# A change to a kernel

A Trainium2 kernel in Tile. Each change is traced through the code before it is run; then its result is given, and at the end why.

## The inputs

From the reference program:

~~~python
kernel_name = 'mk_gnn_ffn_d2_gnn_r16_6a7632'
~~~

The reference program's inputs, by name, type and shape:

~~~text
x: float32 [3125, 256]
src: int32 [50000]
dst: int32 [50000]
L0_gnn_W: float32 [256, 512]
L0_gnn_b: float32 [256]
L0_ffn_Wg: float32 [8, 256]
L0_ffn_bg: float32 [8]
L0_ffn_W1: float32 [8, 1024, 256]
L0_ffn_b1: float32 [8, 1024]
L0_ffn_W2: float32 [8, 256, 1024]
L0_ffn_b2: float32 [8, 256]
L1_gnn_W1: float32 [256, 256]
L1_gnn_W2: float32 [256, 256]
L1_gnn_b: float32 [256]
L1_ffn_router_w: float32 [8, 256]
L1_ffn_w1: float32 [8, 256, 256]
L1_ffn_b1: float32 [8, 256]
L1_ffn_w2: float32 [8, 256, 256]
L1_ffn_b2: float32 [8, 256]
~~~

## The kernel

This version passes the check below. Parts that the changes do not touch are left out, as marked.

~~~python
from contextlib import ExitStack
import concourse.bass as bass
import concourse.tile as tile
from concourse import mybir
from concourse.masks import make_identity
from concourse._compat import with_exitstack
F32 = mybir.dt.float32
F16 = mybir.dt.float16
BF16 = mybir.dt.bfloat16
I32 = mybir.dt.int32
AF = mybir.ActivationFunctionType
OP = mybir.AluOpType
AX = mybir.AxisListType
P = 128
D = 256
N = 3125
T = (N + P - 1) // P
LAST = N - (T - 1) * P
E = 50000
LA = 1
CD = (E + P - 1) // P
GE = 31
GP = GE + 1
NG = (CD + GE - 1) // GE
GC = 20
NK = (E + T * (P - 1)) // P
KC = 416
NE = 8
H = 1024
HC = H // P
KD = D // P
EPS = 1e-5
assert NK <= KC
S = 256
SH = S // P
HALVES = ((0, 13), (13, T))
SETS = 16
ALL = 20
NL = ALL * SH
def tokens(h):
    t0, t1 = HALVES[h]
    return min(t1 * P, N) - t0 * P
# ... lines 43 to 45 left out
GW = (T * GT + P - 1) // P
# ... lines 47 to 49 left out
def groups(n, size, first=0):
    return [(a, min(a + size, n)) for a in range(first, n, size)]
def broadcast_rows(ap, n):
    return bass.AP(tensor=ap.tensor, offset=ap.offset, ap=[[0, P], [1, n]])
@with_exitstack
def gnn_ffn_kernel(ctx: ExitStack, tc: tile.TileContext, x, src_a, src_d, dst_d, dst_row,
# ... lines 56 to 59 left out
    const = ctx.enter_context(tc.tile_pool(name="const", bufs=1))
    keep = ctx.enter_context(tc.tile_pool(name="keep", bufs=1))
    small = ctx.enter_context(tc.tile_pool(name="small", bufs=2))
    psum = ctx.enter_context(tc.tile_pool(name="psum", bufs=2, space=PSUM))
    dram = ctx.enter_context(tc.tile_pool(name="dram", bufs=1, space=bass.MemoryType.DRAM))
    def bank(shape, dtype, tag, bufs=2):
        return psum.tile(shape, dtype, tag=tag, name=tag, bufs=bufs)
# ... lines 67 to 85 left out
    iota_b = const.tile([P, P], BF16)
# ... lines 87 to 91 left out
    before = const.tile([P, NE, NE], BF16)
# ... lines 93 to 123 left out
    fconst = of_first.enter_context(tc.tile_pool(name="fconst", bufs=1, side="right", reuse_waits="tile"))
# ... lines 125 to 138 left out
    rWt = const.tile([P, KD, NE], F32)
# ... lines 140 to 145 left out
    with tc.tile_pool(name="edges", bufs=2) as ep:
# ... lines 147 to 162 left out
        qb = ep.tile([P, NG, GP], BF16, bufs=1)
# ... lines 164 to 214 left out
        last = ep.tile([P, T], F32, bufs=1)
# ... lines 216 to 219 left out
        group = ep.tile([P, T], I32, bufs=1)
# ... lines 221 to 245 left out
    def first_layer(gp, t0, t1):
        ts_ = list(range(t0, t1))
        pick = gp.tile([P, 5, P], F32, name="pick")
        for t in ts_:
            er = gp.tile([P, 2, P], F32, name="er", bufs=6)
            nc.gpsimd.indirect_dma_start(
                out=er.rearrange("p i l -> p (i l)"), out_offset=None, in_=etab.rearrange("c i l -> c (i l)"),
                in_offset=bass.IndirectOffsetOnAxis(ap=chunk[:, t:t + 1], axis=0))
            nc.vector.scalar_tensor_tensor(pick[:, t - t0, :], er[:, 0, :], node[:, t:t + 1], er[:, 1, :],
                                           OP.is_equal, OP.mult)
        pmax = gp.tile([P, 5], F32, name="pmax")
# ... lines 257 to 259 left out
        near = gp.tile([P, 5, D], F32, name="near")
        for t in ts_:
            nc.gpsimd.indirect_dma_start(
                out=near[:, t - t0, :], out_offset=None, in_=x,
                in_offset=bass.IndirectOffsetOnAxis(ap=nbr[:, t:t + 1], axis=0))
# ... lines 265 to 267 left out
        for t in ts_:
            xn = gp.tile([P, 2, D], F32, name="xn2")
            normed(xn[:, 0, :], X[:, t, :], mv, t - t0)
            normed(xn[:, 1, :], near[:, t - t0, :], mg, t - t0)
            pt = bank([P, 2 * KD, P], F32, "tr")
            for k in range(2 * KD):
                nc.tensor.transpose(pt[:, k, :], xn[:, k // KD, (k % KD) * P:(k % KD + 1) * P], ident)
            hT = gp.tile([P, 2 * KD, P], F32, name="hT4")
            nc.scalar.copy(hT, pt)
            po = bank([P, D], F32, "y")
            for k in range(2 * KD):
                nc.tensor.matmul(po, hT[:, k, :], gWt[:, k, :], start=(k == 0), stop=(k == 2 * KD - 1))
            nc.gpsimd.tensor_add(X[:, t, :], X[:, t, :], gbt)
            nc.vector.tensor_add(X[:, t, :], X[:, t, :], po)
    def top2(tp, n, score, score_exp, comb, best, sel):
        shape = [P, n, NE, NE]
        mine = score[:, :, :, None].to_broadcast(shape)
        other = score[:, :, None, :].to_broadcast(shape)
# ... lines 286 to 296 stand in the diff
        total = tp.tile([P, n], F32, name="top_total")
        nc.vector.tensor_reduce(total, comb, AX.X, OP.add)
        nc.vector.tensor_scalar(total, total, 1e-12, None, OP.max)
# ... lines 300 to 308 stand in the diff
    def route_steps(r, rp, h, pl, bias, softmax_first, layer):
        t0, t1 = HALVES[h]
        n = t1 - t0
        score = rp.tile([P, n, NE], F32, name="score")
        if bias is None:
            nc.vector.tensor_copy(score, pl)
        else:
            nc.vector.tensor_tensor(score, pl, bias[:, None, :].to_broadcast([P, n, NE]), OP.add)
        high = rp.tile([P, n], F32, name="high")
        nc.vector.tensor_reduce(high, score, AX.X, OP.max)
        ex = rp.tile([P, n, NE], F32, name="ex")
        nc.vector.tensor_tensor(ex, score, high[:, :, None].to_broadcast([P, n, NE]), OP.subtract)
        nc.scalar.activation(ex, ex, AF.Exp)
        comb = rp.tile([P, n, NE], F32, name="comb")
        best = rp.tile([P, n, NE], F32, name="best")
        sel = rp.tile([P, n, NE], F32, name="sel")
        if softmax_first:
            total = rp.tile([P, n], F32, name="total")
# ... lines 327 to 342 stand in the diff
        yield
        yield
        count = rp.tile([P, NE * n], F32, name="count")
        nc.vector.tensor_copy(count, pp[:, 1].rearrange("p e t -> p (e t)"))
        upto = rp.tile([P, NE, n], F32, name="upto")
        flat = upto.rearrange("p e t -> p (e t)")
        nc.vector.tensor_tensor_scan(flat, ones_f[:, 0:1].to_broadcast([P, NE * n]), count, 0.0,
                                     OP.mult, OP.add)
        yield
        ends = upto[:, :, n - 1]
# ... lines 353 to 357 left out
        nc.vector.tensor_scalar(manyi, many, float(S - 1), None, OP.add)
        nc.vector.tensor_scalar(manyi, manyi, S.bit_length() - 1, None, OP.arith_shift_right)
        sets = rp.tile([P, NE], F32, name="sets")
        nc.vector.tensor_copy(sets, manyi)
        yield
        last = rp.tile([P, NE], F32, name="last")
        nc.vector.tensor_tensor_scan(last, ones_f[:, :NE], sets, 0.0, OP.mult, OP.add)
        r.over = keep.tile([1, 1], F32, tag=f"over{layer}{h}", name="over")
        nc.vector.tensor_scalar(r.over, last[0:1, NE - 1:], -float(SETS), 0.0, OP.add, OP.max)
        yield
        shift = rp.tile([P, NE], F32, name="shift")
        nc.vector.tensor_sub(shift, last, sets)
        nc.vector.tensor_scalar(shift, shift, float(S), None, OP.mult)
        nc.vector.tensor_sub(shift[:, 1:], shift[:, 1:], ends[:, :NE - 1])
        yield
        place = rp.tile([P, NE, n], F32, name="place")
        nc.vector.tensor_sub(place.rearrange("p e t -> p (e t)"), flat, count)
        nc.vector.tensor_add(place, place, pp[:, 0])
        nc.vector.tensor_add(place, place, shift[:, :, None].to_broadcast([P, NE, n]))
        yield
        past = rp.tile([1, ALL, NE], F32, name="past")
        nc.vector.tensor_tensor(past, iota_f[0:1, :ALL, None].to_broadcast([1, ALL, NE]),
                                last[0:1, None, :].to_broadcast([1, ALL, NE]), OP.is_ge)
        who = rp.tile([1, ALL], F32, name="who")
        nc.vector.tensor_reduce(who, past, AX.X, OP.add)
        r.expert = keep.tile([1, ALL], I32, tag=f"expert{layer}{h}", name="expert")
        nc.vector.tensor_scalar(r.expert, who, float(NE - 1), None, OP.min)
        yield
        one = [best, rp.tile([P, n, NE], F32, name="second")]
        nc.vector.tensor_sub(one[1], sel, best)
        at = rp.tile([P, 2, n], F32, name="at")
        r.weight = keep.tile([P, 2, n], F32, tag=f"weight{layer}{h}", name="weight")
        for i in range(2):
            yield
            got = rp.tile([P, n, NE], F32, name="got")
            nc.vector.tensor_mul(got, one[i], place.rearrange("p e t -> p t e"))
            nc.vector.tensor_reduce(at[:, i, :], got, AX.X, OP.add)
            got = rp.tile([P, n, NE], F32, name="got")
            nc.vector.tensor_mul(got, one[i], comb)
            nc.vector.tensor_reduce(r.weight[:, i, :], got, AX.X, OP.add)
# ... lines 398 to 403 stand in the diff
            nc.vector.tensor_scalar(at[:, :, n - 1], at[:, :, n - 1], away, None, OP.add)
        ati = rp.tile([P, 2, n], I32, name="ati")
        nc.vector.tensor_copy(ati, at)
        qi = rp.tile([P, 2, n], I32, name="qi")
        nc.vector.tensor_scalar(qi, ati, P - 1, None, OP.bitwise_and)
        qb = rp.tile([P, 2, n], BF16, name="qb")
        nc.vector.tensor_copy(qb, qi)
        nc.vector.tensor_scalar(qi, ati, 7, None, OP.arith_shift_right)
        cb = rp.tile([P, 2, n], BF16, name="cb")
        nc.vector.tensor_copy(cb, qi)
        cols = []
# ... lines 415 to 423 stand in the diff
            nc.vector.tensor_tensor(col[:, :, 0, :], col[:, :, 1, :],
                                    iota_b[:, 1:n + 1, None].to_broadcast([P, n, NL]), OP.mult)
            nc.vector.tensor_scalar(col[:, :, 1, :], col[:, :, 1, :], row2[:, i:i + 1], None, OP.mult)
            cols.append((lane, col))
        for _ in range(3):
            yield
        pt = bank([P, 2, NL], F32, "sa", 1)
        for i, (lane, col) in enumerate(cols):
            for t in range(n):
                nc.tensor.matmul(pt, lane[:, t, :], col[:, t], start=(i + t == 0), stop=(i + t == n))
# ... lines 434 to 436 left out
        nc.vector.tensor_scalar(low, pt[:, 1, :], -float(2 * P), None, OP.add)
        which = rp.tile([P, NL], F32, name="which")
        nc.vector.scalar_tensor_tensor(which, pt[:, 0, :], float(2 * P), low, OP.mult, OP.add)
        r.put = keep.tile([P, NL], I32, tag=f"put{layer}{h}", name="put")
        r.take = keep.tile([P, NL], I32, tag=f"take{layer}{h}", name="take")
        whole = rp.tile([P, NL], I32, name="whole")
        nc.vector.tensor_scalar(whole, which, 0.0, None, OP.max)
        nc.vector.tensor_scalar(r.take, whole, 1, None, OP.arith_shift_right)
        none = rp.tile([P, NL], F32, name="none")
        nc.vector.tensor_scalar(none, pt[:, 0, :], 0.5, float(1 << 20), OP.is_lt, OP.mult)
# ... lines 447 to 456 stand in the diff
        zero = zeros[:, None, :].to_broadcast([P, whole, D])
        tc.keep_in_program_order(
# ... lines 459 to 468 stand in the diff
                also(t, xn[:, t - t0, :])
        for a, b in groups(t1 - t0, 2):
            pt = bank([P, 2, KD, P], F32, "tr")
            for i in range(a, b):
                for k in range(KD):
                    nc.tensor.transpose(pt[:, i - a, k, :], xn[:, i, k * P:(k + 1) * P], ident)
            hT = sp.tile([P, 2, KD, P], F32, name="hT2")
            nc.scalar.copy(hT[:, :b - a], pt[:, :b - a])
            for i in range(a, b):
# ... lines 478 to 489 stand in the diff
            for b in beside:
                next(b, None)
        def expert(k):
            h, s = sets[k]
            if (h, s) not in who:
                mine = [i for g, i in sets if g == h]
                _, regs = nc.values_load_multi_w_load_instructions(
                    routed[h].expert[0:1, mine[0]:mine[-1] + 1], engines=[mybir.EngineType.SP],
                    min_val=0, max_val=NE - 1,
                    skip_runtime_bounds_check_because="a count of experts, held to NE - 1")
                who.update({(h, i): v for i, v in zip(mine, regs)})
            return bass.ds(who[h, s], 1)
        def load1(k):
            if k < len(sets):
                e = expert(k)
                w1 = fp.tile([P, KD, nh * P], F32, name="w1")
                nc.sync.dma_start(out=w1, in_=W1[e].rearrange("e (k p) h -> p (e k) h", p=P))
                bt = fp.tile([P, 1, nh], F32, name="bt", bufs=3)
                nc.sync.dma_start(out=bt, in_=b1[:, e, :])
                loaded[k] = [w1, bt]
        def load2(k):
            if k < len(sets):
                e = expert(k)
                w2 = fp.tile([P, nh, D], F32, name="w2")
                nc.sync.dma_start(out=w2, in_=W2[e].rearrange("e (c p) d -> p (e c) d", p=P))
                b2t = fp.tile([P, D], F32, name="b2t", bufs=3)
# ... lines 516 to 526 stand in the diff
                    g = fp.tile([P, D], F32, name="g", bufs=SH * ahead)
                    nc.gpsimd.indirect_dma_start(
                        out=g, out_offset=None, in_=tabs[h][0],
                        in_offset=bass.IndirectOffsetOnAxis(ap=routed[h].take[:, c:c + 1], axis=0))
                    taken[k].append(g)
                most -= 1
        def turn(k):
            if k < len(sets):
                px = bank([P, KD, S], F32, "tr")
                for j in range(SH):
                    for i in range(KD):
                        nc.tensor.transpose(px[:, i, j * P:(j + 1) * P], taken[k][j][:, i * P:(i + 1) * P], ident)
# ... lines 539 to 564 stand in the diff
                        nc.tensor.matmul(py, hid[:, c, j * P:(j + 1) * P], w2[:, c, :],
# ... lines 566 to 588 stand in the diff
                              in_=ytab[2 * (t0 - first) * P:2 * (whole - first) * P, :]
                              .rearrange("(t p i) d -> p t i d", p=P, i=2))
        if t1 == T:
            nc.sync.dma_start(out=y2[:LAST, T - 1 - t0],
                              in_=ytab[2 * (T - 1 - first) * P:, :].rearrange("(p i) d -> p i d", i=2))
        return y2
    def combine(h, weight, y2, t0, t):
        n = P if t < T - 1 else LAST
        i0 = t - HALVES[h][0]
# ... lines 598 to 606 stand in the diff
    def store(t0, t1):
        whole = min(t1, T - 1)
        if whole > t0:
            nc.sync.dma_start(out=out[t0 * P:whole * P, :].rearrange("(t p) d -> p t d", p=P),
                              in_=X[:, t0:whole, :])
        if t1 == T:
            nc.sync.dma_start(out=out[(T - 1) * P:, :], in_=X[:LAST, T - 1, :])
    atab = dram.tile([T, P, T * P], BF16, name="atab")
    itab = dram.tile([GW * P, W], F32, name="itab")
    missed = keep.tile([1, 1], F32)
    some_in = keep.tile([P, T], F32)
    qs = keep.tile([P, GW * P], BF16)
    cs = keep.tile([P, GW * P], BF16)
    def windows():
        with tc.tile_pool(name="windows", bufs=1, reuse_waits="tile") as wp:
# ... lines 622 to 625 left out
            first = wp.tile([P, GW * P], F16)
            nc.vector.tensor_copy(first, firsti.rearrange("p g l -> p (g l)"))
# ... lines 628 to 630 left out
            for j in range(nf + 1):
                if j < nf:
                    less[j] = wp.tile([P, GW * P], BF16, name="less", bufs=3)
                    nc.vector.tensor_scalar(less[j], first, ff[:, j:j + 1], None, OP.is_gt)
# ... lines 635 to 644 left out
            for g in range(GW):
                nc.gpsimd.indirect_dma_start(
                    out=win[:, g].rearrange("p i l -> p (i l)"), out_offset=None,
                    in_=wtab.rearrange("c i l -> c (i l)"),
                    in_offset=bass.IndirectOffsetOnAxis(ap=begin_i[:, g:g + 1], axis=0))
            for _ in range(12):
                yield
            group = wp.tile([P, GW], I32)
# ... lines 653 to 663 left out
            of = wp.tile([P, GW, P], I32, name="w1")
# ... lines 665 to 698 left out
        for _ in range(8):
# ... lines 700 to 710 left out
    def count_edges(hp, t0, t1):
# ... lines 712 to 725 left out
        for _ in range(4):
            yield
        for i in range(2 * t0, 2 * t1):
# ... lines 729 to 731 left out
            if i % 2 == 0:
                at = hp.tile([P, T, P], BF16, name="at")
            g0 = i % 2 * n
            for g in range(0, n, 4):
# ... lines 736 to 738 left out
                nc.scalar.copy(at[:, :, W * (g0 + g):W * (g0 + g + 4)].rearrange("p i (g w) -> p i g w", w=W),
                               pa.rearrange("p g i w -> p i g w"))
                yield
            if i % 2:
                nc.scalar.dma_start(out=atab[t], in_=at.rearrange("p i d -> p (i d)"))
    weights1 = (fW1, fb1, fW2, fb2)
    weights2 = (mw1, mb1, mw2, mb2)
    tabs1 = [tables(h, 1) for h in range(2)]
    routed1 = [None, Routed()]
    into = keep.tile([P, GW, W], F32)
    with tc.tile_pool(name="ffn", bufs=2, reuse_waits="tile") as fp:
        with tc.tile_pool(name="gnn", bufs=2, reuse_waits="tile") as gp, tc.tile_pool(name="score", bufs=2, reuse_waits="tile") as sp:
            pl = [bank([P, b - a, NE], F32, ("sa", "sb")[h], 1) for h, (a, b) in enumerate(HALVES)]
            for h, (a, b) in enumerate(HALVES):
                for t0, t1 in groups(b, 5, a):
                    first_layer(gp, t0, t1)
                    score(sp, h, t0, t1, pl[h], fWgt, tabs1[h][0])
                    if t0 < 10:
                        clear(tabs1[t0 // 5][1])
                if h == 0:
                    with tc.tile_pool(name="route", bufs=1, reuse_waits="tile") as rp:
                        routed1[0] = route(rp, 0, pl[0], fbgt, False, 1)
        def beside_first():
            yield from windows()
            with tc.tile_pool(name="route", bufs=1, reuse_waits="tile") as rp:
                yield from route_steps(routed1[1], rp, 1, pl[1], fbgt, False, 1)
# ... lines 765 to 770 stand in the diff
        stats = kp.tile([P, T, 2], F32)
# ... lines 772 to 779 stand in the diff
                    yield
                mv = stats[:, t0:t1, :]
                for i in range(t1 - t0):
                    st = small.tile([P, 6], F32, tag="st", name="st", bufs=4)
                    nc.vector.bn_stats(st, X[:, t0 + i, :])
                    nc.vector.bn_aggr(mv[:, i, :], st)
                nc.scalar.activation(mv[:, :, 1], mv[:, :, 1], AF.Sqrt, bias=eps)
                yield
                yield
                scale = small.tile([P, 5], F32, name="scale")
                nc.vector.reciprocal(mv[:, :, 1], mv[:, :, 1])
                nc.vector.tensor_mul(scale[:, :t1 - t0], mv[:, :, 1], deg[:, t0:t1])
                lines = []
                for t in range(t0, t1):
                    line = cp.tile([P, D], F32, name="line")
                    nc.vector.tensor_scalar(line, X[:, t, :], mv[:, t - t0, 0:1], scale[:, t - t0:t - t0 + 1],
                                            OP.subtract, OP.mult)
                    nc.scalar.copy(parts[:, t, 0, :], line)
                    lines.append(line)
                yield
                yield
                rests = []
                for t in range(t0, t1):
                    rest = cp.tile([P, D], F32, name="rest")
                    nc.vector.tensor_sub(rest, lines[t - t0], parts[:, t, 0, :])
                    nc.scalar.copy(parts[:, t, 1, :], rest)
                    rests.append(rest)
                yield
                yield
# ... lines 809 to 820 stand in the diff
        unfit_i = keep.tile([1, 1], I32)
        nc.vector.tensor_copy(unfit_i, unfit)
    def dense(gp, t, s, feat, some, emb, sq):
        both = gp.tile([P, 2, D], F32, name="both", bufs=2)
        nc.vector.scalar_tensor_tensor(both[:, 0, :], s, deg[:, t:t + 1], feat, OP.mult, OP.add)
        nc.vector.scalar_tensor_tensor(both[:, 1, :], s, deg[:, t:t + 1], feat, OP.mult, OP.mult)
        pt = bank([P, 2 * KD, P], F32, "tr")
        for k in range(2 * KD):
            nc.tensor.transpose(pt[:, k, :], both[:, k // KD, (k % KD) * P:(k % KD + 1) * P], ident)
        hT = gp.tile([P, 2 * KD, P], F32, name="hT4", bufs=2)
        nc.scalar.copy(hT, pt)
        po = bank([P, D], F32, "y")
        for k in range(2 * KD):
            nc.tensor.matmul(po, hT[:, k, :], (hW1t if k < KD else hW2t)[:, k % KD, :],
                             start=(k == 0), stop=(k == 2 * KD - 1))
        nc.vector.scalar_tensor_tensor(emb, po, some, hbt, OP.mult, OP.add)
        nc.vector.scalar_tensor_tensor(emb, emb, 0.01, emb, OP.mult, OP.max)
        junk = gp.tile([P, D], F32, name="junk", bufs=2)
# ... lines 839 to 843 left out
        nc.vector.reciprocal(sq[:, :n], sq[:, :n])
        for t in range(t0, t1):
            nc.vector.scalar_tensor_tensor(X[:, t, :], emb[:, t - t0, :], sq[:, t - t0, :],
                                           X[:, t, :], OP.mult, OP.add)
    def plus_normed(t, xn):
# ... lines 849 to 855 stand in the diff
            def load(t):
                if t % 8 < 6:
                    at[t] = ap.tile([P, T, P], BF16, name="at")
                else:
                    at[t] = gp.tile([P, T, P], BF16, name="at2", bufs=2)
                nc.sync.dma_start(out=at[t].rearrange("p i d -> p (i d)"), in_=atab[t])
            for t in range(8):
                if t == 6:
                    for _ in combine_and_split(1):
                        pass
                load(t)
            spans = [g for a, b in HALVES for g in groups(b, 5, a)]
            state = {}
            def finish_tile(sp, t, s):
                t0, t1 = next(g for g in spans if g[0] <= t < g[1])
                if t == t0:
                    state["emb"] = gp.tile([P, 5, D], F32, name="emb", bufs=2)
                    state["sq"] = gp.tile([P, 5, 1], F32, name="sq", bufs=2)
                feat = gp.tile([P, D], F32, name="feat", bufs=2)
                normed(feat, X[:, t, :], stats, t)
                i = t - t0
                dense(gp, t, s, feat, some_in[:, t:t + 1], state["emb"][:, i, :], state["sq"][:, i, :])
                if t == t1 - 1:
                    unit(state["emb"], state["sq"], t0, t1)
# ... lines 880 to 892 stand in the diff
                    for i, (a, b) in enumerate(batch):
                        for t in range(a, b):
                            if t >= 8:
                                load(t)
# ... lines 897 to 900 left out
                    if n == 0:
                        turns = [(HALVES[0], batch[:3]), (HALVES[0], batch[3:]), (HALVES[1], batch)]
                    else:
                        turns = [((0, T), batch)]
                    for (i0, i1), some in turns:
                        for i in range(i0, i1):
                            for a, b in some:
                                for t in range(a, b):
                                    for k in range(3):
                                        nc.tensor.matmul(sums[a][:, t - a, :], at[t][:, i, :],
                                                         parts[:, i, k, :], start=False,
                                                         stop=(i == T - 1 and k == 2 and t == b - 1))
                    for a, b in batch:
                        for t in range(a, b):
                            finish_tile(sp, t, sums[a][:, t - a, :])
        with tc.tile_pool(name="ffn2", bufs=3, side="right", reuse_waits="tile") as fp:
            def beside_third():
# ... lines 918 to 927 stand in the diff
                        combine(0, routed2[0].weight, y2, t0, t)
# ... lines 929 to 936 stand in the diff
            nc.vector.tensor_copy(over_i, over)
# ... lines 938 to 944 stand in the diff
                    combine_all(fp, h, routed2[h], tabs2[h][1], True, store)
    def to_the_end_by_edges():
        with tc.tile_pool(name="ffn", bufs=2, reuse_waits="tile") as fp:
            combine_all(cp, 1, routed1[1], tabs1[1][1], False)
            for h in range(2):
                experts(fp, [(h, s) for s in range(SETS, ALL)], routed1, tabs1, weights1, HC, AF.Relu, 4,
                        fresh=True)
                combine_all(cp, h, routed1[h], tabs1[h][1], True)
        with tc.tile_pool(name="sorted", bufs=1) as op:
# ... lines 954 to 956 left out
            with tc.tile_pool(name="sort", bufs=1) as sp:
                def work(tag, dtype, n=CD):
                    return sp.tile([P, KC], dtype, tag=tag, name=tag)[:, :n]
                def sort_steps():
                    di = di_all
                    si = si_all
                    ti = work("i2", I32)
                    nc.vector.tensor_scalar(ti, di, 7, None, OP.arith_shift_right)
                    tb = sp.tile([P, CD], BF16)
                    nc.vector.tensor_copy(tb, ti)
                    hot = sp.tile([P, CD, T], BF16)
                    pcnt = bank([T, CD], F32, "sa", 1)
                    for a, b in groups(CD, 4 * GC):
                        n = b - a
                        nc.vector.tensor_tensor(hot[:, a:b], tb[:, a:b, None].to_broadcast([P, n, T]),
                                                iota_b[:, None, :T].to_broadcast([P, n, T]), OP.is_equal)
                        for c in range(a, b):
                            nc.tensor.matmul(pcnt[:, c:c + 1], hot[:, c, :], ones_b, start=True, stop=True)
                    cnt = work("f0", F32)[:T]
# ... lines 976 to 993 left out
                    first = sp.tile([T, 1], F32)
# ... lines 995 to 999 left out
                    ptile = bank([1, KC], F32, "tr")
# ... lines 1001 to 1007 left out
                    place = work("f4", F32)
# ... lines 1009 to 1059 left out
            with tc.tile_pool(name="gnn2", bufs=1) as gp:
                feat = gp.tile([P, T, D], F32)
                table = dram.tile([N, D + 1], F32)
                for t0, t1 in groups(T, 5):
                    mv = norm_stats(lambda t: X[:, t, :], list(range(t0, t1)), "x")
                    for t in range(t0, t1):
                        normed(feat[:, t, :], X[:, t, :], mv, t - t0)
                        line = gp.tile([P, D + 1], F32, name="line", bufs=2)
# ... lines 1068 to 1070 left out
                        nc.sync.dma_start(out=table[t * P:t * P + n, :], in_=line[:n, :])
                acc = gp.tile([P, T, D + 1], F32)
                nc.vector.memset(acc, 0.0)
                GK = 16
                for k0, k1 in groups(NK, GK):
                    _, at = nc.values_load_multi_w_load_instructions(
                        dtile[0:1, k0:k1], engines=[mybir.EngineType.DVE], min_val=0, max_val=T - 1,
                        skip_runtime_bounds_check_because="a count of tiles, held to T - 1")
                    for k in range(k0, k1):
                        g = gp.tile([P, D + 1], F32, bufs=12)
                        nc.gpsimd.indirect_dma_start(
                            out=g, out_offset=None, in_=table,
                            in_offset=bass.IndirectOffsetOnAxis(ap=idx[:, k:k + 1], axis=0))
                        to = gp.tile([P, P], F32, bufs=4)
                        nc.vector.tensor_scalar(to, iota_f[:, :P], local[:, k:k + 1], None, OP.is_equal)
                        ps = bank([P, D + 1], F32, "y" if k % 2 else "big")
                        nc.tensor.matmul(ps, to, g, start=True, stop=True)
                        into = acc[:, bass.ds(at[k - k0], 1), :]
                        nc.vector.tensor_add(into, into, ps[:, None, :])
                for t0, t1 in groups(T, 5):
                    emb = gp.tile([P, 5, D], F32, name="emb", bufs=2)
                    sq = gp.tile([P, 5, 1], F32, name="sq", bufs=2)
                    some = gp.tile([P, 5, 1], F32, name="some", bufs=2)
                    nc.vector.tensor_scalar(some[:, :t1 - t0], acc[:, t0:t1, D:], 0.5, None, OP.is_gt)
                    for t in range(t0, t1):
                        i = t - t0
                        dense(gp, t, acc[:, t, :D], feat[:, t, :], some[:, i, :], emb[:, i, :], sq[:, i, :])
                    unit(emb, sq, t0, t1)
        tabs2 = [tables(h, 2) for h in range(2)]
        routed2 = []
        for h, (a, b) in enumerate(HALVES):
            with tc.tile_pool(name="score2", bufs=2, reuse_waits="tile") as sp, tc.tile_pool(name="route2", bufs=1, reuse_waits="tile") as rp:
                pl = bank([P, b - a, NE], F32, "sb", 1)
# ... lines 1104 to 1110 stand in the diff
                combine_all(cp, h, routed2[h], tabs2[h][1], False, store)
    other = nc.values_load(unfit_i[0:1, 0:1], min_val=0, max_val=E + 2 * (ALL - SETS),
                           skip_runtime_bounds_check_because="edges and sets that do not fit")
    with tc.If(other == 0) as fits_all:
# ... lines 1115 to 1117 left out
def _layout(i):
# ... lines 1119 to 1122 left out
    return {
# ... lines 1124 to 1141 left out
        "mb1": i["L1_ffn_b1"].reshape(NE, KD, P).transpose(2, 0, 1),
# ... lines 1143 to 1145 left out
def kernel(**inputs):
# ... lines 1147 to 1150 left out
    arrays, args = {}, []
    for name, a in _layout({k: np.asarray(v) for k, v in inputs.items()}).items():
        a = np.ascontiguousarray(a)
        arrays[f"in_{name}"] = a
        args.append(nc.dram_tensor(f"in_{name}", a.shape, mybir.dt.from_np(a.dtype), kind="ExternalInput").ap())
    args.append(nc.dram_tensor("out", [N, D], F32, kind="ExternalOutput").ap())
# ... lines 1157 to 1160 left out
~~~

## The check

Each version is built for the chip and then run in the instruction-level simulator with its race detector on. The run must end, and the outputs must be finite and agree with the reference within bounds. A version can fail by a data race, a semaphore race, a deadlock, NaN or inf, wrong values, a read of memory that it has not written, or a refusal by the build. The simulator fills memory that was never written with NaN and refuses most reads of bytes that still belong to an earlier tile. Tile gives a tile its slot at its first write; tiles of one tag take their slots in the order in which the code first writes them, while other ready work may be reordered; a deadlock over slots is found when the kernel is built.

## Change 1, to the kernel above

~~~diff
--- before.py
+++ after.py
@@ -286,11 +286,15 @@
         beat = tp.tile(shape, BF16, name="top_beat")
         tie = tp.tile(shape, BF16, name="top_tie")
         nc.vector.tensor_tensor(beat, other, mine, OP.is_gt)
+        yield
         nc.vector.tensor_tensor(tie, other, mine, OP.is_equal)
+        yield
         nc.vector.tensor_mul(tie, tie, before[:, None, :, :].to_broadcast(shape))
         nc.vector.tensor_add(beat, beat, tie)
+        yield
         rank = tp.tile([P, n, NE], F32, name="top_rank")
         nc.vector.tensor_reduce(rank, beat, AX.X, OP.add)
+        yield
         nc.vector.scalar_tensor_tensor(comb, rank, 1.5, score_exp, OP.is_lt, OP.mult)
         nc.vector.tensor_scalar(best, rank, 0.5, None, OP.is_lt)
         nc.vector.tensor_scalar(sel, rank, 1.5, None, OP.is_lt)
@@ -300,9 +304,11 @@
         nc.vector.reciprocal(total, total)
         nc.vector.tensor_mul(comb, comb, total[:, :, None].to_broadcast([P, n, NE]))
     class Routed:
-        pass
-    def route(*args):
-        r = Routed()
+        def __init__(self, listed=True):
+            self.listed = listed
+            self.done = False
+    def route(*args, listed=True):
+        r = Routed(listed)
         for _ in route_steps(r, *args):
             pass
         return r
@@ -327,16 +333,18 @@
             nc.vector.tensor_reduce(total, ex, AX.X, OP.add)
             nc.vector.reciprocal(total, total)
             nc.vector.tensor_mul(ex, ex, total[:, :, None].to_broadcast([P, n, NE]))
-            top2(rp, n, ex, ex, comb, best, sel)
+            yield
+            yield from top2(rp, n, ex, ex, comb, best, sel)
         else:
-            top2(rp, n, score, ex, comb, best, sel)
+            yield
+            yield from top2(rp, n, score, ex, comb, best, sel)
         if t1 == T:
             nc.vector.tensor_scalar(sel[:, n - 1, :], sel[:, n - 1, :], real, None, OP.mult)
             nc.vector.tensor_scalar(best[:, n - 1, :], best[:, n - 1, :], real, None, OP.mult)
         selb = rp.tile([P, NE, n], BF16, name="selb")
         nc.vector.tensor_copy(selb, sel.rearrange("p t e -> p e t"))
-        yield
-        yield
+        for _ in range(3):
+            yield
         pp = bank([P, 2, NE, n], F32, "sa", 1)
         nc.tensor.matmul(pp[:, 0], upper_b, selb, start=True, stop=True)
         nc.tensor.matmul(pp[:, 1], all_b, selb, start=True, stop=True)
@@ -398,6 +406,15 @@
         yield
         r.weight_x = keep.tile([P, 2, n], F32, tag=f"weightx{layer}{h}", name="weight_x")
         nc.vector.scalar_tensor_tensor(r.weight_x, at, float(SETS * S) - 0.5, r.weight, OP.is_gt, OP.mult)
+        if not r.listed:
+            nc.vector.tensor_sub(r.weight, r.weight, r.weight_x)
+            assert t1 < T
+            r.place = keep.tile([P, 2, n], I32, tag=f"place{layer}{h}", name="place")
+            r.place_y = keep.tile([P, 2, n], I32, tag=f"placey{layer}{h}", name="place_y")
+            nc.vector.tensor_copy(r.place, at)
+            nc.vector.tensor_scalar(r.place_y, at, float(SETS * S - 1), None, OP.min)
+            r.done = True
+            return
         if t1 == T:
             away = rp.tile([P, 1], F32, name="away")
             nc.vector.tensor_scalar(away, real, -float(NL * P), float(NL * P), OP.mult, OP.add)
@@ -415,9 +432,10 @@
         for i in range(2):
             yield
             lane = rp.tile([P, n, P], BF16, name=f"lane{i}")
-            nc.vector.tensor_tensor(lane, qb[:, i, :, None].to_broadcast([P, n, P]),
-                                    iota_b[:, None, :].to_broadcast([P, n, P]), OP.is_equal)
-            yield
+            for a, b in groups(n, 7):
+                nc.vector.tensor_tensor(lane[:, a:b], qb[:, i, a:b, None].to_broadcast([P, b - a, P]),
+                                        iota_b[:, None, :].to_broadcast([P, b - a, P]), OP.is_equal)
+                yield
             col = rp.tile([P, n, 2, NL], BF16, name=f"col{i}")
             nc.vector.tensor_tensor(col[:, :, 1, :], cb[:, i, :, None].to_broadcast([P, n, NL]),
                                     iota_b[:, None, :NL].to_broadcast([P, n, NL]), OP.is_equal)
@@ -447,10 +465,10 @@
         nc.vector.tensor_tensor(r.put, which, none, OP.max)
         r.done = True
         yield
-    def tables(h, layer):
-        xtab = dram.tile([(HALVES[h][1] - HALVES[h][0]) * P, D], F32, name=f"xtab{layer}{h}")
-        ytab = dram.tile([2 * tokens(h), D], F32, name=f"ytab{layer}{h}")
-        return xtab, ytab
+    def tables(h, layer, listed=True):
+        rows = ((HALVES[h][1] - HALVES[h][0]) * P, 2 * tokens(h)) if listed else (ALL * S, ALL * S)
+        return (dram.tile([rows[0], D], F32, name=f"xtab{layer}{h}{int(listed)}"),
+                dram.tile([rows[1], D], F32, name=f"ytab{layer}{h}{int(listed)}"))
     def clear(ytab):
         rows = ytab.shape[0]
         whole = rows // P
@@ -459,10 +477,10 @@
             nc.sync.dma_start(out=ytab[:whole * P, :].rearrange("(p r) d -> p r d", p=P), in_=zero))
         if rows > whole * P:
             tc.keep_in_program_order(nc.sync.dma_start(out=ytab[whole * P:, :], in_=zeros[:rows - whole * P, :]))
-    def score(sp, h, t0, t1, pl, Wt, xtab, also=None):
+    def score(sp, h, t0, t1, pl, Wt, xtab, also=None, kept=None):
         first = HALVES[h][0]
         mv = norm_stats(lambda t: X[:, t, :], list(range(t0, t1)), "x")
-        xn = sp.tile([P, 5, D], F32, name="xn5")
+        xn = kept if kept is not None else sp.tile([P, 5, D], F32, name="xn5")
         for t in range(t0, t1):
             normed(xn[:, t - t0, :], X[:, t, :], mv, t - t0)
             if also:
@@ -478,12 +496,18 @@
                 for k in range(KD):
                     nc.tensor.matmul(pl[:, t0 + i - first, :], hT[:, i - a, k, :], Wt[:, k, :],
                                      start=(k == 0), stop=(k == KD - 1))
-        nc.sync.dma_start(out=xtab[(t0 - first) * P:(t1 - first) * P, :].rearrange("(t p) d -> p t d", p=P),
-                          in_=xn[:, :t1 - t0, :])
+        if kept is None:
+            nc.sync.dma_start(out=xtab[(t0 - first) * P:(t1 - first) * P, :].rearrange("(t p) d -> p t d", p=P),
+                              in_=xn[:, :t1 - t0, :])
+    def alone(dma, table, fresh=False):
+        group = f"{table.name}{fresh}"
+        tc.declare_no_dep(dma.ins, group=group, reason="other rows of the table")
+        tc.add_to_no_dep_group(group, dma.ins)
     ENGINES = {mybir.EngineType.PE, mybir.EngineType.DVE, mybir.EngineType.Activation,
                mybir.EngineType.Pool, mybir.EngineType.SP}
-    def experts(fp, sets, routed, tabs, weights, nh, act, ahead, beside=(), fresh=False):
+    def experts(fp, sets, routed, tabs, weights, nh, act, ahead, beside=(), fresh=False, early=0):
         W1, b1, W2, b2 = weights
+        lead = 2 if nh > 2 else 3
         beside = list(beside)
         who, loaded, taken, turned = {}, {}, {}, {}
         def slot():
@@ -516,11 +540,19 @@
                 nc.sync.dma_start(out=b2t, in_=b2[e, :].to_broadcast([P, D]))
                 loaded[k] += [w2, b2t]
         def take(upto, most):
-            while len(taken) < min(upto, len(sets)) and most:
+            while len(taken) < len(sets) and most:
                 k = len(taken)
+                if k >= (upto if routed[sets[k][0]].listed else upto - ahead + 3):
+                    return
                 h, s = sets[k]
-                if not (routed[h] and getattr(routed[h], "done", False)):
+                if not routed[h].done:
                     return
+                if not routed[h].listed:
+                    g = fp.tile([P, SH, D], F32, name="rows", bufs=4)
+                    nc.sync.dma_start(out=g, in_=tabs[h][0][s * S:(s + 1) * S, :].rearrange("(j p) d -> p j d", p=P))
+                    taken[k] = [g[:, j, :] for j in range(SH)]
+                    most -= 1
+                    continue
                 taken[k] = []
                 for j in range(SH):
                     c = s * SH + j
@@ -539,26 +571,29 @@
                 turned[k] = fp.tile([P, KD, S], F32, name="xs", bufs=2)
                 nc.vector.tensor_copy(turned[k], px)
         with tc.manual_schedule(engines=ENGINES):
-            for k in range(2):
+            for _ in range(early):
+                slot()
+            take(1 + ahead, 1)
+            for k in range(lead):
                 load1(k)
                 load2(k)
-            take(ahead, ahead)
+            take(1 + ahead, ahead)
             turn(0)
             for k, (h, s) in enumerate(sets):
                 w1, bt, w2, b2t = loaded[k]
                 hid = fp.tile([P, nh, S], F32, name="hid", bufs=2)
-                for c0, c1 in groups(nh, 2):
+                for c in range(nh):
                     ph = bank([P, 2, S], F32, "big")
-                    for c in range(c0, c1):
-                        for i in range(KD):
-                            nc.tensor.matmul(ph[:, c - c0, :], w1[:, i, c * P:(c + 1) * P], turned[k][:, i, :],
-                                             start=(i == 0), stop=(i == KD - 1))
-                        nc.scalar.activation(hid[:, c, :], ph[:, c - c0, :], act, bias=bt[:, 0, c:c + 1])
-                        slot()
-                load1(k + 2)
-                take(k + 1 + ahead, 3)
+                    for i in range(KD):
+                        nc.tensor.matmul(ph[:, 0, :], w1[:, i, c * P:(c + 1) * P], turned[k][:, i, :],
+                                         start=(i == 0), stop=(i == KD - 1))
+                    nc.scalar.activation(hid[:, c, :], ph[:, 0, :], act, bias=bt[:, 0, c:c + 1])
+                    slot()
+                load1(k + lead)
                 turn(k + 1)
+                take(k + 2 + ahead, 3)
                 slot()
+                ys = fp.tile([P, SH, D], F32, name="ys", bufs=3)
                 for j in range(SH):
                     py = bank([P, D], F32, "y")
                     for c in range(nh):
@@ -566,23 +601,31 @@
                                          start=(c == 0), stop=(c == nh - 1))
                         if c == nh // 2 and nh > 2:
                             slot()
-                    ys = fp.tile([P, D], F32, name="ys", bufs=6)
-                    nc.vector.tensor_add(ys, py, b2t)
-                    c = s * SH + j
-                    put = nc.gpsimd.indirect_dma_start(
-                        out=tabs[h][1], out_offset=bass.IndirectOffsetOnAxis(ap=routed[h].put[:, c:c + 1], axis=0),
-                        in_=ys, in_offset=None, bounds_check=2 * tokens(h) - 1, oob_is_err=False)
-                    group = f"{tabs[h][1].name}{fresh}"
-                    tc.declare_no_dep(put.ins, group=group, reason="other rows of the table")
-                    tc.add_to_no_dep_group(group, put.ins)
+                    nc.vector.tensor_add(ys[:, j, :], py, b2t)
+                    if routed[h].listed:
+                        c = s * SH + j
+                        alone(nc.gpsimd.indirect_dma_start(
+                            out=tabs[h][1], out_offset=bass.IndirectOffsetOnAxis(ap=routed[h].put[:, c:c + 1], axis=0),
+                            in_=ys[:, j, :], in_offset=None, bounds_check=2 * tokens(h) - 1, oob_is_err=False),
+                            tabs[h][1], fresh)
                     slot()
-                load2(k + 2)
+                load2(k + lead)
+                if not routed[h].listed:
+                    nc.sync.dma_start(out=tabs[h][1][s * S:(s + 1) * S, :].rearrange("(j p) d -> p j d", p=P), in_=ys)
             for b in beside:
                 for _ in b:
                     pass
-    def results(fp, h, ytab, t0, t1):
+    def results(fp, h, r, ytab, t0, t1, over=False, bufs=2):
         first = HALVES[h][0]
-        y2 = fp.tile([P, 2, 2, D], F32, name="y2", bufs=2)
+        y2 = fp.tile([P, 2, 2, D], F32, name="y2", bufs=bufs)
+        if not r.listed:
+            for t in range(t0, t1):
+                for i in range(2):
+                    nc.gpsimd.indirect_dma_start(
+                        out=y2[:, t - t0, i, :], out_offset=None, in_=ytab if over else ytab[:SETS * S, :],
+                        in_offset=bass.IndirectOffsetOnAxis(
+                            ap=(r.place if over else r.place_y)[:, i, t - first:t - first + 1], axis=0))
+            return y2
         whole = min(t1, T - 1)
         if whole > t0:
             nc.sync.dma_start(out=y2[:, :whole - t0],
@@ -598,9 +641,9 @@
         for i in range(2):
             nc.vector.scalar_tensor_tensor(X[:n, t, :], y2[:n, t - t0, i, :], weight[:n, i, i0:i0 + 1],
                                            X[:n, t, :], OP.mult, OP.add)
-    def combine_all(fp, h, r, ytab, over, then=lambda t0, t1: None):
+    def combine_all(fp, h, r, ytab, over, then=lambda t0, t1: None, bufs=2):
         for t0, t1 in groups(HALVES[h][1], 2, HALVES[h][0]):
-            y2 = results(fp, h, ytab, t0, t1)
+            y2 = results(fp, h, r, ytab, t0, t1, over, bufs)
             for t in range(t0, t1):
                 combine(h, r.weight_x if over else r.weight, y2, t0, t)
             then(t0, t1)
@@ -765,6 +808,9 @@
             with tc.tile_pool(name="onehots", bufs=2, reuse_waits="tile") as hp:
                 yield from total_in(hp, into)
                 yield from count_edges(hp, 0, T)
+            for _ in range((SETS + 1) * 13 - steps[0]):
+                yield
+            yield from combine_and_split(0)
         of_first.close()
         kp = ctx.enter_context(tc.tile_pool(name="parts", bufs=1, side="right", reuse_waits="tile"))
         cp = ctx.enter_context(tc.tile_pool(name="comb1", bufs=2, side="right", reuse_waits="tile"))
@@ -772,8 +818,8 @@
         parts = kp.tile([P, T, 3, D], BF16)
         def combine_and_split(h):
             for t0, t1 in groups(HALVES[h][1], 2, HALVES[h][0]):
-                y2 = results(cp, h, tabs1[h][1], t0, t1)
-                for _ in range(5):
+                y2 = results(cp, h, routed1[h], tabs1[h][1], t0, t1)
+                for _ in range(4):
                     yield
                 for t in range(t0, t1):
                     combine(h, routed1[h].weight, y2, t0, t)
@@ -809,12 +855,13 @@
                 for t in range(t0, t1):
                     nc.gpsimd.tensor_sub(parts[:, t, 2, :], rests[t - t0], parts[:, t, 1, :])
                 yield
-        def beside_second():
-            for _ in range((SETS + 1) * 13):
-                yield
-            yield from combine_and_split(0)
+        steps = [0]
+        def counted(work):
+            for _ in work:
+                steps[0] += 1
+                yield
         experts(fp, [(h, s) for h in range(2) for s in range(SETS)], routed1, tabs1, weights1, HC, AF.Relu, 4,
-                [beside_first(), beside_second()])
+                [counted(beside_first())])
         unfit = keep.tile([1, 1], F32)
         nc.vector.tensor_add(unfit, routed1[0].over, routed1[1].over)
         nc.vector.tensor_add(unfit, unfit, missed)
@@ -849,7 +896,7 @@
         nc.gpsimd.tensor_add(X[:, t, :], X[:, t, :], xn)
     def to_the_end():
         tabs2 = [tables(h, 2) for h in range(2)]
-        routed2 = [None, Routed()]
+        routed2 = [Routed(), Routed()]
         with tc.tile_pool(name="ahead", bufs=6, side="right", reuse_waits="tile") as ap, \
                 tc.tile_pool(name="prod", bufs=1, reuse_waits="tile") as gp:
             at = {}
@@ -880,13 +927,23 @@
                     h = int(t0 >= HALVES[1][0])
                     if t0 == HALVES[h][0]:
                         state["pl"] = bank([P, HALVES[h][1] - t0, NE], F32, "sb", 1)
-                    score(sp, h, t0, t1, state["pl"], rWt, tabs2[h][0], plus_normed)
-                    if t0 < 10:
-                        clear(tabs2[t0 // 5][1])
+                    score(sp, h, t0, t1, state["pl"], rWt, tabs2[h][0], plus_normed,
+                          None)
                     if h == 0 and t1 == HALVES[0][1]:
+                        r = routed2[0]
                         with tc.tile_pool(name="route2", bufs=1, reuse_waits="tile") as rp:
-                            routed2[0] = route(rp, 0, state["pl"], None, True, 2)
-            with tc.tile_pool(name="score2", bufs=2, reuse_waits="tile") as sp:
+                            for _ in route_steps(r, rp, 0, state["pl"], None, True, 2):
+                                pass
+                        for t in range(0):
+                            for i in range(2):
+                                alone(nc.gpsimd.indirect_dma_start(
+                                    out=tabs2[0][0], in_=state["kept"][:, t, :], in_offset=None,
+                                    out_offset=bass.IndirectOffsetOnAxis(ap=r.place[:, i, t:t + 1], axis=0)),
+                                    tabs2[0][0])
+            state["kept"] = gp.tile([P, 1, D], F32, name="kept")
+            clear(tabs2[0][1])
+            clear(tabs2[1][1])
+            with tc.tile_pool(name="score2", bufs=1, reuse_waits="tile") as sp:
                 pairs = groups(T, 2)
                 for n, batch in enumerate([pairs[:4]] + [[p] for p in pairs[4:]]):
                     sums = {}
@@ -918,10 +975,10 @@
                 with tc.tile_pool(name="route3", bufs=1, reuse_waits="tile") as rp:
                     yield from route_steps(routed2[1], rp, 1, state["pl"], None, True, 2)
             def beside_fourth():
-                for _ in range((SETS + 2) * 5):
+                for _ in range((SETS + 1) * 5 + 3):
                     yield
                 for t0, t1 in groups(HALVES[0][1], 2):
-                    y2 = results(cp, 0, tabs2[0][1], t0, t1)
+                    y2 = results(cp, 0, routed2[0], tabs2[0][1], t0, t1)
                     for _ in range(3):
                         yield
                     for t in range(t0, t1):
@@ -929,8 +986,9 @@
                         yield
                     store(t0, t1)
             experts(fp, [(h, s) for h in range(2) for s in range(SETS)], routed2, tabs2, weights2, KD, AF.Gelu,
-                    SETS, [beside_third(), beside_fourth()])
-            combine_all(cp, 1, routed2[1], tabs2[1][1], False, store)
+                    8, [beside_third(), beside_fourth()])
+            with tc.tile_pool(name="last", bufs=1, reuse_waits="tile") as lp:
+                combine_all(lp, 1, routed2[1], tabs2[1][1], False, store, 6)
             over = small.tile([1, 1], F32, name="over2")
             nc.vector.tensor_add(over, routed2[0].over, routed2[1].over)
             over_i = small.tile([1, 1], I32, name="over_i")
@@ -938,7 +996,7 @@
         more = nc.values_load(over_i[0:1, 0:1], min_val=0, max_val=2 * (ALL - SETS),
                               skip_runtime_bounds_check_because="sets over SETS, of two halves")
         with tc.If(more > 0):
-            with tc.tile_pool(name="ffn2", bufs=2, reuse_waits="tile") as fp:
+            with tc.tile_pool(name="ffn2", bufs=3, reuse_waits="tile") as fp:
                 for h in range(2):
                     experts(fp, [(h, s) for s in range(SETS, ALL)], routed2, tabs2, weights2, KD, AF.Gelu, 4,
                             fresh=True)
@@ -1104,7 +1162,7 @@
                 for t0, t1 in groups(b, 5, a):
                     score(sp, h, t0, t1, pl, rWt, tabs2[h][0], plus_normed)
                 routed2.append(route(rp, h, pl, None, True, 2))
-        with tc.tile_pool(name="ffn2", bufs=2, reuse_waits="tile") as fp:
+        with tc.tile_pool(name="ffn2", bufs=3, reuse_waits="tile") as fp:
             for h in range(2):
                 clear(tabs2[h][1])
                 experts(fp, [(h, s) for s in range(ALL)], routed2, tabs2, weights2, KD, AF.Gelu, 4)
~~~

### Trace

**Step 1. The hunks in order.**
- `top2`: four `yield`s added, so it becomes a generator.
- `Routed`: gains `listed`, `done`; `route` passes `listed`.
- `route_steps`: `yield from top2`; two yields become three; new `if not r.listed` branch; `lane` is written in groups of 7.
- `tables`: `listed` argument, names suffixed.
- `score`: `kept` argument.
- `alone`: wraps the no-dependency declaration.
- `experts`: `early`, `lead`; `take` bound changed; one `"big"` PSUM tile per `c`; `turn` before `take`; `ys` becomes `[P, SH, D]`, bufs 3.
- `results`, `combine_all`: arguments `r`, `over`, `bufs`.
- `beside_first` absorbs `beside_second`, timed by `steps`; `combine_and_split` waits 4 yields instead of 5.
- `to_the_end`: `routed2` preset, `clear` moved up, tile `kept`, `score2` bufs 1, `range(0)` loop.
- `beside_fourth` delay changed; `ahead` 16 → 8; pool `last` with `y2` bufs 6.
- Two `ffn2` pools go from bufs 2 to 3.

**Step 2. Dead code.** No call passes `listed=False` or `early`, and `kept` is `None`. The unlisted branches and the `range(0)` body never trace. `state["kept"]` is never written, so it never takes a slot. The printed lines do not show how the builder treats an untouched tile; no finding rests on it.

**Step 3. `manual_schedule`.** `experts` runs under `tc.manual_schedule(engines=ENGINES)`, so the position of each traced instruction relative to the `slot()` calls matters. Slots per set:
- Layer 1 (nh = 8): 8 + 1 + 2 × 2 = 13, matching `(SETS + 1) * 13`.
- Layer 2 (nh = 2): 2 + 1 + 2 = 5, since `nh > 2` is false. This matches `* 5`.

**Step 4. Is `routed[1].done` set before half 1's first set is turned, layer 2?** `turn(16)` runs in trip k = 15 and reads `taken[16]`, which must come from the `take` of trip 14 or earlier, since `take` now follows `turn`. That `take` comes after 14 × 5 + 2 = 72 slots.

Yields in `route_steps` before `done`:
- 1 + 4 (`top2`) + 3 + 2 = 10
- five single yields, then 2 in the `at` loop, then 1: 18
- per i: 1 + `groups(12, 7)` = 2 groups = 3, so 6: 24
- 3 more: 27

A few more could lie in lines left out. `done` is set near slot 28, well before 72. `load1(k + 3)` calls `expert(16)` in trip 13, slot 67, and `r.expert` exists from about slot 15. No missing key arises.

**Step 5. The same question, layer 1.** `beside_first` runs `windows()` first: 12 printed yields, with more in lines left out. Route then adds about 28. `load1(16)` comes in trip 14 at slot 14 × 13 + 8 = 190. The new yields add about 8 steps over the passing version: 5 + 1 + 2. The length of `windows` is left out.

**Step 6. Does `combine_and_split(0)` trace after all half-0 puts?** The last put of set 15 is in trip 15, before slot 208. `counted` increments `steps` after each yield, so at the `range(221 - steps[0])` line `steps` equals the yields made so far. The combine therefore starts at slot 221 or later.

If `count_edges` runs longer, the range is empty and the start is later still. The tail `for b in beside: for _ in b` drains the rest. `combine_and_split` and `steps` are bound before `experts` first advances the generator, and the reads of `ytab` follow the puts.

**Step 7. `beside_fourth`.** The delay is 17 × 5 + 3 = 88 yields. The half-0 puts end before slot 80, so `results` at slot 89 reads a finished table.

**Step 8. Slots of `g` against `take`.** `g` has `bufs=SH * ahead`, which holds `ahead` sets.
- Prologue: `take(1+ahead, 1)` takes set 0. `take(1+ahead, ahead)` takes sets 1..ahead, which is ahead + 1 sets before `turn(0)` is traced.

Does set `ahead` wait on a slot that can never be freed? It needs set 0's slots, released by the PE transposes of `turn(0)`. Those need set 0's gathers, earlier on the GpSimd queue, and a `"tr"` bank. Nothing on PE ahead of them waits on the blocked gather, so the wait resolves.

In trip k, `turn(k+1)` is traced first, then `take` reaches set k+1+ahead, which reuses set k+1's slots just read.
- Layer 2, ahead 8: at k = 6 the bound is 16, and set 15 reuses set 7, turned in that trip.
- At k = 22 set 31 is taken; afterwards `len(taken) < len(sets)` stops the loop.
- With four sets (16..19) the prologue takes all four into 8 slots.

No cycle forms.

**Step 9. Weights with `lead = 3`.** `w1` and `w2` use the pool default. All three layer-2 pools are now bufs 3, and `bt`, `b2t` have `bufs=3`.
- `load1(k+3)` is traced after set k's matmuls and activations, and reuses slot k.
- `load2(k+3)` follows set k's second matmuls and adds.
- Layer 1 keeps lead 2 with bufs 2.

On the SP queue a blocked load waits only on compute traced before it. The prologue fills exactly three slots.

**Step 10. PSUM.** `ph` is 2 × 256 × 4 = 2 KiB, one bank, now allocated per `c`. Only `ph[:, 0, :]` is written (start at i = 0) and read. Two buffers alternate, so the tag total is unchanged.

**Step 11. `ys` and the puts.** `ys[:, j, :]` is written by the add before the put reads it. It is a contiguous 1 KiB per partition. Space is 3 × 2 KiB, against 6 × 1 KiB before. `alone` forms the group `f"{table.name}{fresh}"` as before. Each put reads its own freshly written slice, and writes rows given by `put`.

**Step 12. Moved `clear`.** Both layer-2 `ytab` clears are now traced before the scoring loop, still ahead of every put. The clears are not in the no-dependency group, so the puts stay ordered behind them. `r = routed2[0]` is filled by the drained `route_steps`, with `done` true.

**Step 13. `lane` groups.** For n = 13 the groups are (0,7), (7,13); for n = 12 they are (0,7), (7,12). Every column is written before the matmuls read it.

**Step 14. Space.**
- Pool `last`: 6 × 4 KiB = 24 KiB. Half 1 has 6 pairs of tiles.
- `g` falls from 32 to 16 KiB, and the `route3` pool has closed by then.
- `score2` halves.
- The two fallback `ffn2` pools grow by 4 KiB each.
- `route` pool tiles are unchanged.

The total cannot be formed from the printed lines; net growth in `to_the_end` while `last` is open is about 8 KiB.

**Step 15. Weighing.** No certain fault appears. The remaining risks are the extra prologue gather under the manual schedule, the untouched `kept` tile, and space for `last`. The riskiest new access is the gather of set `ahead` into set 0's `g` slots. It is closed by `turn(0)`, whose transposes depend on earlier gathers and a `"tr"` bank. The forecast is a pass, with a deadlock or build refusal as the lesser alternatives.

Verdict before the run: it passes the check (chance of passing: 72 in 100).

### Result

The version deadlocked.

~~~text
DeadlockException: Deadlock detected!
Tile both_7829 (needed by I-7830, InstTensorScalarPtr from kernel.py::872) is waiting for a slot of tag 'both' (without tag= or offset=, a tile's tag is its name) of pool 'prod' (bufs=2); all of that tag's slots are held by both_7787, both_7808.
Tile feat_8025 (needed by I-8026, InstTensorScalarPtr from kernel.py::241) is waiting for a slot of tag 'feat' (without tag= or offset=, a tile's tag is its name) of pool 'prod' (bufs=2); all of that tag's slots are held by feat_7827, feat_8004.
Tile at2_9568 (needed by I-9569, InstDMACopy from kernel.py::908) is waiting for a slot of tag 'at2' (without tag= or offset=, a tile's tag is its name) of pool 'prod' (bufs=2); all of that tag's slots are held by at2_8706, at2_8708.
Tile hT2_7769 (needed by I-7770, InstTensorCopy from kernel.py::494) is waiting for a slot of tag 'hT2' (without tag= or offset=, a tile's tag is its name) of pool 'score2' (bufs=1); all of that tag's slots are held by hT2_7758.
Tile sb_7723 (needed by I-7760, InstMatmult from kernel.py::497) is waiting for a slot of tag 'sb' (without tag= or offset=, a tile's tag is its name) of pool 'psum' (bufs=1); all of that tag's slots are held by sb_7006.
Tile tr_7790 (needed by I-7791, InstMatmult from kernel.py::876) is waiting for a slot of tag 'tr' (without tag= or offset=, a tile's tag is its name) of pool 'psum' (bufs=2); all of that tag's slots are held by tr_7764, tr_7775.
Tile big_8710 (needed by I-8711, InstMatmult from kernel.py::956) is waiting for a slot of tag 'big' (without tag= or offset=, a tile's tag is its name) of pool 'psum' (bufs=2); all of that tag's slots are held by big_7852, big_8117.
Tile at_9835 (needed by I-9836, InstDMACopy from kernel.py::908) is waiting for a slot of tag 'at' (without tag= or offset=, a tile's tag is its name) of pool 'ahead' (bufs=6); all of that tag's slots are held by at_8904, at_8906, at_9170, at_9172, at_9370, at_9372.
[cut]
~~~

## Trying a fix

The change's `bufs=1` for `score2` leaves one slot for `hT2`. `score` of tiles 0 to 4 makes three groups. `hT2_7758` holds that slot for I-7760, which needs `sb_7723`, the scores' bank. `sb_7006` is likely the first batch's fourth sum, for tiles 6 and 7, and is freed only by their `dense`. The other groups' `tr_7764` and `tr_7775` wait for `hT2` copies and fill both `tr` slots, so `tr_7790`, the transposes of tile 5, cannot start; `both_7787` and `both_7808` stay held and `both_7829` waits. With two `hT2` slots only the third group keeps a `tr` bank. The repair must leave one `tr` slot for `dense`. Giving two slots to `hT2` alone suffices and keeps `xn5` single; other `score` pools already have two.

~~~diff
--- before.py
+++ after.py
@@ -491,5 +491,5 @@
                 for k in range(KD):
                     nc.tensor.transpose(pt[:, i - a, k, :], xn[:, i, k * P:(k + 1) * P], ident)
-            hT = sp.tile([P, 2, KD, P], F32, name="hT2")
+            hT = sp.tile([P, 2, KD, P], F32, name="hT2", bufs=2)
             nc.scalar.copy(hT[:, :b - a], pt[:, :b - a])
             for i in range(a, b):
~~~

Two `hT2` copies can wait for `sb` while one `tr` slot serves tiles 5, 6 and 7 in turn; their `dense` reads free `sb_7006`, and the scores proceed. The patch adds 2 KiB per partition to `score2`, still 5 KiB below the passing version's two `xn5` and two `hT2`. The remaining risk is a hidden fault in the layer-2 experts: the early gather of set 8, or the space of `last`. A pass is the likelier outcome. Chance of passing: 77 in 100.

The patched version passed the check.

The run confirms that a second `hT2` slot alone clears the deadlock, a cure for the check; the patched version was not run on a chip. It gives up 2 KiB of the saving in `score2` and no overlap. That `sb_7006` is a pair's sum remains a guess at left-out lines. "The repair must leave one `tr` slot for `dense`" is too strong: calling `score` only after the batch's last `finish_tile` would, by the printed order, free the sums first.

## Why change 1 failed

The message shows the deciding rule at work: a tile waits while all slots of its tag are held. A holder is freed only after its readers have run. The wait of `pl` on `sb` likely stood in the original kernel too. There two `hT2` slots let two of the three `tr` tiles be copied out, so while the scores waited one `tr` slot stayed open for `dense`.

On a chip. The build stops while the instructions are being ordered, so no program exists and nothing reaches a chip.

The trace in hindsight. Step 14 disposed of the faulty hunk in two words, "`score2` halves", as a matter of space only. No step listed the tags that inherit the pool default (`xn5`, `hT2`) or asked whether one slot suffices.

The printed code shows `pl` opened on `"sb"` at tile 4, while `pairs[:4]` covers tiles up to 7 in one batch of sums. With tr 2, y 2, big 2, sa 1, sb 1 filling all eight banks, `sb` was a likely home of a sum, though the line that picks the tags is left out.

Step 4 miscounted: six single yields are printed, not five, so `done` follows 28 printed yields, not 27; its conclusion stands. Step 15 found no fault, and its list of remaining risks left out the single slot of `hT2`. The gather that it called riskiest, that of set `ahead`, and the space for `last` are unchanged in the patched version, which passes.

To carry over. When a pool's default `bufs` is lowered, list each tag that inherits it and count how many of its tiles can be held while their readers wait for a slot of another tag, in PSUM or in SBUF. Then check that the producers left waiting do not hold every slot needed by the work that frees that tag.
